# A change to a kernel

A Trainium2 kernel in raw Bass. Each change is traced through the code before it is run; then its result is given, and at the end why.

## The inputs

The reference program's inputs, by name, type and shape:

~~~text
L0_attn_x: float32 [1, 2048, 512]
L0_attn_w_qkv: float32 [1536, 512]
L0_attn_b_qkv: float32 [1536]
L0_attn_w_out: float32 [512, 512]
L0_attn_b_out: float32 [512]
L0_ffn_gate_W_packed: int32 [4096, 256]
L0_ffn_gate_scales: float32 [4096, 16]
L0_ffn_up_W_packed: int32 [4096, 256]
L0_ffn_up_scales: float32 [4096, 16]
L0_ffn_down_W_packed: int32 [512, 2048]
L0_ffn_down_scales: float32 [512, 128]
~~~

## The kernel

This version passes the check below. Parts that the changes do not touch are left out, as marked.

~~~python
from contextlib import ExitStack
import concourse.bass as bass
from concourse import mybir
ALU = mybir.AluOpType
ACT = mybir.ActivationFunctionType
AX = mybir.AxisListType
F32 = mybir.dt.float32
F32R = mybir.dt.float32r
F16 = mybir.dt.float16
BF16 = mybir.dt.bfloat16
I32 = mybir.dt.int32
P = 128
TOKENS = 2048
D = 512
KT = D // P
TB = 512
NTB = TOKENS // TB
# ... lines 18 to 25 left out
HEADS = 16
HD = D // HEADS
TT = TOKENS // P
VCOLS = HD + 1
LANE = 64
SM_SCALE = 1.0 / float(HD) ** 0.5
EPS = 1e-5
CODE = 2.0 ** 14
GELU_A = 0.044715
GELU_C = 0.7978845608028654
FFN_BACK = CODE * CODE * CODE * 0.25
MASKED = -1e30
def f32(ap):
    return ap.bitcast(F32)
def cols(i, n):
    return slice(i * n, (i + 1) * n)
def split_products(pe, out, w_high, w_low, x_high, x_low, first, last):
# ... lines 43 to 56 stand in the diff
        self.pairs_ready = sem("pairs_ready")
        self.mean_ready = sem("mean_ready")
        self.centred_ready = sem("centred_ready")
        self.squares_ready = sem("squares_ready")
        self.square_pairs_ready = sem("square_pairs_ready")
# ... lines 62 to 67 stand in the diff
    def sum_pairs(self, engine, tb):
        if self.x_loaded is not None:
            engine.wait_ge(self.x_loaded[tb], 16)
        if tb >= 1:
            engine.wait_ge(self.mean_ready, tb)
        engine.tensor_tensor(self.pairs, self.x[:, 0:2, cols(tb, TB)], self.x[:, 2:4, cols(tb, TB)],
                             ALU.add).then_inc(self.pairs_ready, 1)
    def mean(self, pe, tb):
        if tb == 0:
            pe.wait_ge(self.constants_ready, 2)
# ... lines 78 to 80 left out
        for k in range(2):
            last = pe.matmul(self.mean_bank[tb % 2], self.averager[:], self.pairs[:, k, :],
                             start=(k == 0), stop=(k == 1))
        last.then_inc(self.mean_ready, 1)
    def centre(self, dve, tb):
        dve.wait_ge(self.mean_ready, tb + 1)
        if tb >= 2:
            dve.wait_ge(self.low_ready, KT * (tb - 1))
        dve.tensor_tensor(self.centred[tb % 2], self.x[:, :, cols(tb, TB)],
                          self.mean_bank[tb % 2].unsqueeze(1).broadcast_to([P, KT, TB]),
                          ALU.subtract).then_inc(self.centred_ready, 1)
    def square(self, act, tb):
        act.wait_ge(self.centred_ready, tb + 1)
        if tb >= 1:
            act.wait_ge(self.variance_ready, tb)
        for k in range(KT):
            act.activation(self.squares[:, k, :], self.centred[tb % 2][:, k, :], ACT.Square)\
               .then_inc(self.squares_ready, 1)
    def sum_square_pairs(self, dve, tb):
        dve.wait_ge(self.squares_ready, KT * (tb + 1))
        dve.tensor_tensor(self.squares[:, 0:2, :], self.squares[:, 0:2, :], self.squares[:, 2:4, :],
                          ALU.add).then_inc(self.square_pairs_ready, 1)
# ... lines 103 to 125 stand in the diff
            act.activation(self.x_high[:, k, cols(tb, TB)], self.centred[tb % 2][:, k, :], ACT.Copy)\
               .then_inc(self.high_ready, 1)
    def low(self, pool, tb):
        for k in range(KT):
            pool.wait_ge(self.high_ready, KT * tb + k + 1)
            pool.tensor_tensor(self.x_low[:, k, cols(tb, TB)], self.centred[tb % 2][:, k, :],
                               f32(self.x_high[:, k, cols(tb, TB)]), ALU.subtract).then_inc(self.low_ready, 1)
def ffn(nc, tag, x, bank, packed, scales, x_in, x_out):
    with ExitStack() as ctx:
        def sb(name, shape, dtype):
            return ctx.enter_context(nc.sbuf_tensor(f"{tag}_{name}", shape, dtype))
        def sem(name):
            return ctx.enter_context(nc.semaphore(f"{tag}_{name}"))
        x_high = sb("x_high", [P, KT, TOKENS], F32R)
        x_low = sb("x_low", [P, KT, TOKENS], F32R)
# ... lines 141 to 144 left out
        with ExitStack() as overlaid:
            def norm_sb(name, shape):
                return overlaid.enter_context(nc.sbuf_tensor(f"{tag}_{name}", shape, F32))
            centred0 = norm_sb("centred0", [P, KT, TB])
            squares = norm_sb("squares", [P, KT, TB])
            pairs = norm_sb("pairs", [P, 2, TB])
        w_high, w_low = [None, None], [None, None]
        for s in (1, 0):
            w_high[s] = sb(f"w_high{s}", [P, 2, NPIECE, PIECE], F32R)
            w_low[s] = sb(f"w_low{s}", [P, 2, NPIECE, PIECE], F32R)
# ... lines 155 to 161 stand in the diff
        gate_bank, up_bank, down_bank = bank[0:2], bank[2:4], bank[4:8]
        square = [gelu[:, n, :] for n in range(2)]
        cubic = [gelu[:, 2 + n, :] for n in range(2)]
# ... lines 165 to 171 stand in the diff
        weight_ready = sem("weight_ready")
        w_high_ready = sem("w_high_ready")
        w_low_ready = sem("w_low_ready")
        gate_up_ready = sem("gate_up_ready")
        square_ready = sem("gate_square_ready")
        cubic_ready = sem("cubic_ready")
        tanh_ready = sem("tanh_ready")
        gated_ready = sem("gated_ready")
        product_ready = sem("product_ready")
# ... lines 181 to 185 left out
        block = ctx.enter_context(nc.Block())
        @block.sync
        def _(sp):
# ... lines 189 to 193 left out
            if x_in is not None:
                sp.dma_start(x[:, :, cols(0, TB)], x_in[:, :, cols(0, TB)]).then_inc(x_loaded[0], 16)
            for piece in range(NPIECE):
                load_words(0, piece)
            if x_in is not None:
                for tb in range(1, NTB):
                    sp.dma_start(x[:, :, cols(tb, TB)], x_in[:, :, cols(tb, TB)]).then_inc(x_loaded[tb], 16)
# ... lines 201 to 204 left out
            if x_out is not None:
                for tb in range(NTB):
                    for k in range(KT):
                        st = NTB * (NGROUP - 1) + tb
                        sp.wait_ge(down_free, KT * st + KT + k + 1)
                        sp.dma_start(x_out[:, k, cols(tb, TB)], x[:, k, cols(tb, TB)]).then_inc(stored, 16)
                sp.wait_ge(stored, 16 * NTB * KT)
        @block.tensor
        def _(pe):
            def gate_up_tile(gg, s, tb, m, first=False, norm=False):
                if not first:
                    pe.wait_ge(product_ready, 16 * gg + (8 * s + 2 * tb + m - 1))
                for out, piece in ((gate_bank[m], GATE), (up_bank[m], UP)):
                    if m == 0 and tb == 0:
                        pe.wait_ge(w_low_ready, 6 * gg + (3 * s + piece + 1))
                    for k in range(KT):
# ... lines 221 to 223 left out
                        w = slice(c * GROUP + m * P, c * GROUP + (m + 1) * P)
                        last = split_products(
                            pe, out, w_high[s][:, b, piece, w], w_low[s][:, b, piece, w],
                            x_high[:, k, cols(tb, TB)], x_low[:, k, cols(tb, TB)],
                            k == 0, k == KT - 1)
                last.then_inc(gate_up_ready, 1)
# ... lines 230 to 232 left out
            def down(gg, s, tb):
# ... lines 234 to 236 left out
                for k in range(KT):
                    pe.wait_ge(down_free, 32 * gg + (16 * s + 4 * tb + k + 1))
                    for m in range(2):
                        last = split_products(
                            pe, down_bank[k], w_high[s][:, m, DOWN, cols(k, P)],
                            w_low[s][:, m, DOWN, cols(k, P)],
                            inner[:, tb % 2, m, 0, :], inner[:, tb % 2, m, 1, :], m == 0, m == 1)
                    last.then_inc(down_ready, 1)
            def group(gg, s, last_group):
                for tb in range(NTB):
                    if tb < NTB - 1:
                        gate_up(gg, s, tb + 1)
                    elif not last_group:
                        gate_up(gg + s, 1 - s, 0)
                    down(gg, s, tb)
            n.mean(pe, 0)
# ... lines 253 to 267 stand in the diff
            gate_up(0, 0, 3, norm=True)
            down(0, 0, 2)
            gate_up(0, 1, 0)
            down(0, 0, 3)
            group(0, 1, False)
            with pe.Fori(1, NGROUP // 2 - 1) as gg:
                group(gg, 0, False)
                group(gg, 1, False)
            group(NGROUP // 2 - 1, 0, False)
            group(NGROUP // 2 - 1, 1, True)
        @block.vector
        def _(dve):
            def unpack(gg, s, piece, first=False):
# ... lines 281 to 299 left out
                dve.tensor_tensor(weight[:, q % 2, :, :], halves,
                                  word_scales[:, piece, :].unsqueeze(1).broadcast_to([P, 2, PIECE]),
                                  ALU.mult).then_inc(weight_ready, 1)
            def gelu_tiles(gg, s, tb, tiles=range(2), first=False):
                for m in tiles:
                    i = 8 * s + 2 * tb + m
                    dve.wait_ge(square_ready, 16 * gg + (i + 1))
                    dve.scalar_tensor_tensor(out=cubic[m], in0=square[m], scalar=1.0 / GELU_A,
                                             in1=gate_bank[m], op0=ALU.add, op1=ALU.mult)\
                       .then_inc(cubic_ready, 1)
                    dve.wait_ge(tanh_ready, 16 * gg + (i + 1))
                    dve.scalar_tensor_tensor(out=cubic[m], in0=square[m], scalar=1.0,
                                             in1=gate_bank[m], op0=ALU.add, op1=ALU.mult)\
                       .then_inc(gated_ready, 1)
                    dve.wait_ge(gated_ready, 16 * gg + (i + 1))
                    if not first:
                        dve.wait_ge(inner_low_ready, 16 * gg + (i - 1))
                    dve.tensor_tensor(product[m], cubic[m], up_bank[m], ALU.mult)\
                       .then_inc(product_ready, 1)
            def add_down(gg, s, tb):
                for k in range(KT):
                    dve.wait_ge(down_ready, 32 * gg + (16 * s + 4 * tb + k + 1))
                    dve.scalar_tensor_tensor(out=x[:, k, cols(tb, TB)], in0=down_bank[k],
                                             scalar=FFN_BACK, in1=x[:, k, cols(tb, TB)],
                                             op0=ALU.mult, op1=ALU.add).then_inc(down_free, 1)
            def group(gg, s, last_group):
                for tb in range(NTB):
                    if tb < NTB - 1:
                        gelu_tiles(gg, s, tb + 1)
                    elif not last_group:
                        gelu_tiles(gg + s, 1 - s, 0)
# ... lines 331 to 359 stand in the diff
            unpack(0, 1, GATE)
            unpack(0, 1, UP)
            gelu_tiles(0, 0, 3)
            add_down(0, 0, 2)
            unpack(0, 1, DOWN)
            gelu_tiles(0, 1, 0)
            add_down(0, 0, 3)
            group(0, 1, False)
# ... lines 368 to 373 left out
        def _(act):
# ... lines 375 to 379 left out
            def gelu_tiles(gg, s, tb, tiles=range(2), after_down=None):
                for m in tiles:
                    i = 8 * s + 2 * tb + m
                    act.wait_ge(gate_up_ready, 16 * gg + (i + 1))
                    act.activation(square[m], gate_bank[m], ACT.Square, scale=CODE).then_inc(square_ready, 1)
                    act.wait_ge(cubic_ready, 16 * gg + (i + 1))
                    act.activation(square[m], cubic[m], ACT.Tanh, scale=GELU_C * GELU_A * CODE)\
                       .then_inc(tanh_ready, 1)
                    act.wait_ge(product_ready, 16 * gg + (i + 1))
                    if after_down is not None:
                        act.wait_ge(down_ready, KT * (after_down + 1))
                    act.activation(inner[:, tb % 2, m, 0, :], product[m], ACT.Copy).then_inc(inner_high_ready, 1)
            def group(gg, s, last_group):
                for tb in range(NTB):
                    if tb < NTB - 1:
                        gelu_tiles(gg, s, tb + 1)
                    elif not last_group:
                        gelu_tiles(gg + s, 1 - s, 0)
                    if tb < NPIECE and not last_group:
                        weight_high(gg + s, 1 - s, tb)
            act.wait_ge(n.constants_ready, 2)
# ... lines 401 to 410 left out
            gelu_tiles(0, 0, 0)
# ... lines 412 to 414 left out
            gelu_tiles(0, 0, 1)
            n.standard_deviation(act, 3)
            n.high(act, 3)
            gelu_tiles(0, 0, 2, after_down=0)
            act.wait_ge(n.low_ready, KT * NTB)
            weight_high(0, 1, GATE)
            weight_high(0, 1, UP)
            gelu_tiles(0, 0, 3)
            weight_high(0, 1, DOWN)
            gelu_tiles(0, 1, 0)
# ... lines 425 to 431 left out
        def _(pool):
# ... lines 433 to 437 left out
            def gelu_tiles(gg, s, tb):
                for m in range(2):
                    pool.wait_ge(inner_high_ready, 16 * gg + (8 * s + 2 * tb + m + 1))
                    pool.tensor_tensor(inner[:, tb % 2, m, 1, :], product[m],
                                       f32(inner[:, tb % 2, m, 0, :]), ALU.subtract)\
                        .then_inc(inner_low_ready, 1)
            def group(gg, s, last_group):
                for tb in range(NTB):
                    if tb < NTB - 1:
                        gelu_tiles(gg, s, tb + 1)
                    elif not last_group:
                        gelu_tiles(gg + s, 1 - s, 0)
# ... lines 450 to 458 left out
            gelu_tiles(0, 0, 0)
            weight_low(0, 0, DOWN)
            n.low(pool, 2)
            gelu_tiles(0, 0, 1)
            n.low(pool, 3)
            gelu_tiles(0, 0, 2)
            weight_low(0, 1, GATE)
            weight_low(0, 1, UP)
            gelu_tiles(0, 0, 3)
            weight_low(0, 1, DOWN)
            gelu_tiles(0, 1, 0)
# ... lines 470 to 475 left out
def tiles_of_block(b):
# ... lines 477 to 479 left out
    spread = [kt for j in range(4) for kt in (2 * j, 2 * j + 1, diagonal[j])]
    return spread + list(range(8, 4 * b))
# ... lines 482 to 521 left out
class Heads:
    STACK = 3 * HD
    ROWS = STACK + 2
    LOAD = 7 * 16
    def __init__(self, nc, ctx, max_bank, qk_parts, v_parts):
        def sb(name, shape, dtype):
            return ctx.enter_context(nc.sbuf_tensor(name, shape, dtype))
        def sem(name):
            return ctx.enter_context(nc.semaphore(name))
        self.queries, self.keys, self.values = [], [], []
        with ExitStack() as overlaid:
            self.norm_centred = overlaid.enter_context(nc.sbuf_tensor("qkv_centred", [P, 2, KT, TB], F32))
            self.norm_pairs = overlaid.enter_context(nc.sbuf_tensor("qkv_pairs", [P, 2, TB], F32))
        self.add_slot(nc, ctx)
        self.max_bank, self.qk_parts, self.v_parts = max_bank, qk_parts, v_parts
        self.chunk_max = sb("chunk_max", [P, 2, 4, NTB], F32)
        self.minus_max = sb("minus_max", [P, 2, 4], F32)
        self.max_parts = sb("max_parts", [P, 2, 4, 2], F32R)
        self.ident = sb("ident", [P, P], F32)
        self.ident_r = sb("ident_r", [P, P], F32R)
        self.ident_b = sb("ident_b", [P, P], BF16)
        self.key_mask = sb("key_mask", [P, P], F32)
        self.query_mask = sb("query_mask", [P, TB], F32)
        self.masked = sb("masked", [P, 2, TB], F32)
        self.token = sb("token", [P, len(DIAGONAL)], F32)
        self.key_mask_b = sb("key_mask_b", [P, P], BF16)
        with ExitStack() as overlaid:
            self.wv = overlaid.enter_context(nc.sbuf_tensor("wv", [P, KT, D], F32))
            self.wv_high = overlaid.enter_context(nc.sbuf_tensor("wv_high", [P, KT, D], F32R))
            self.wv_low = overlaid.enter_context(nc.sbuf_tensor("wv_low", [P, KT, D], F32R))
        self.add_slot(nc, ctx)
        self.filled = sem("filled")
        self.constants_ready = sem("heads_constants_ready")
        self.loaded = [sem(f"head_loaded{i}") for i in range(3)]
        self.max_scores_ready = sem("max_scores_ready")
        self.max_taken = sem("max_taken")
        self.max_steps = sem("max_steps")
        self.max_parts_ready = sem("max_parts_ready")
        self.rows_in_bank = sem("rows_in_bank")
        self.rows_ready = sem("rows_ready")
    def add_slot(self, nc, ctx):
        i = len(self.queries)
        self.queries.append(ctx.enter_context(nc.sbuf_tensor(f"queries{i}", [self.ROWS, TOKENS], F32R)))
        self.keys.append(ctx.enter_context(nc.sbuf_tensor(f"keys{i}", [self.ROWS, TOKENS], F32R)))
        self.values.append(ctx.enter_context(nc.sbuf_tensor(f"values{i}", [P, TT, LANE], F32)))
    def fill_ones(self, engine, i):
        engine.memset(f32(self.keys[i][self.STACK:self.ROWS, :]), 1.0).then_inc(self.constants_ready, 1)
        engine.memset(self.values[i][:, :, HD:LANE], 1.0).then_inc(self.constants_ready, 1)
    def load(self, sp, h, i):
        for part, row in ((0, 0), (1, HD), (0, 2 * HD)):
            sp.dma_start(f32(self.queries[i][row:row + HD, :]),
                         self.qk_parts[part, bass.ds(h * HD, HD), :]).then_inc(self.loaded[i], 16)
        for part, row in ((0, 0), (0, HD), (1, 2 * HD)):
            sp.dma_start(f32(self.keys[i][row:row + HD, :]),
                         self.qk_parts[part, bass.ds(h * HD + D, HD), :]).then_inc(self.loaded[i], 16)
        sp.dma_start(self.values[i][:, :, 0:HD],
                     self.v_parts[bass.ds(h, 1)].rearrange("o p t c -> (o p) t c")).then_inc(self.loaded[i], 16)
    def wait_for_max_bank(self, pe, hp, s, item):
        before = place_of(s, item) - MAX_BANKS
# ... lines 581 to 585 left out
        else:
            pe.wait_ge(self.rows_ready, 12 * hp + (NTB * s + RANK[j] + 1))
    def max_chunk(self, pe, hp, s, m):
# ... lines 589 to 595 left out
        last = pe.matmul(out[:, 0:width], self.queries[i][0:self.STACK, cols(qt, P)],
                         self.keys[i][0:self.STACK, c * TB:c * TB + width], start=True, stop=True,
                         skip_group_check=True)
        last.then_inc(self.max_scores_ready, 1)
    def rows(self, pe, hp, s, b, alone=False):
# ... lines 601 to 603 left out
        for j in range(4):
            last = pe.matmul(self.max_bank[max_bank_of(s, ("rows", b))][0:2, cols(j, P)],
                             self.max_parts[:, b % 2, j, :], self.ident_r[:],
                             start=True, stop=True, skip_group_check=True)
        last.then_inc(self.rows_in_bank, 1)
    def take_max(self, dve, hp, s, m):
# ... lines 610 to 616 left out
        else:
# ... lines 618 to 623 left out
            dve.tensor_tensor_reduce(out=self.masked[:, d % 2, 0:width], in0=scores, in1=self.query_mask[:, TB - width:TB],
                                     scale=1.0, scalar=MASKED, op0=ALU.add, op1=ALU.max,
# ... lines 626 to 638 left out
    def store_rows(self, act, hp, s, b):
        act.wait_ge(self.rows_in_bank, 12 * hp + (4 * s + RANK[b] + 1))
        act.activation(self.queries[s % 3][self.STACK:self.ROWS, cols(b, TB)],
                       self.max_bank[max_bank_of(s, ("rows", b))][0:2, :], ACT.Copy).then_inc(self.rows_ready, 1)
FIRST_MAXIMA = 2 * NTB + 7
LEFT_TO_LAST = 3
def head_items_after(ep, s, tb):
    steps = 2 * KT * NTB - FIRST_MAXIMA
    i = 2 * NTB * ep + NTB * s + tb - FIRST_MAXIMA
# ... lines 648 to 651 left out
def project_in(nc, x, bank, w_v, b_v, w_qk, b_qk, qk_parts, v_parts, heads):
    with ExitStack() as ctx:
        def sb(name, shape, dtype):
            return ctx.enter_context(nc.sbuf_tensor(name, shape, dtype))
        def sem(name):
            return ctx.enter_context(nc.semaphore(name))
        ITEM_BANKS = 4
        NTILES = 2 * KT
        wt_high, wt_low = [None, None], [None, None]
        for s in (1, 0):
            wt_high[s] = sb(f"wt_high{s}", [P, KT, P], F32R)
            wt_low[s] = sb(f"wt_low{s}", [P, KT, P], F32R)
# ... lines 664 to 670 stand in the diff
        wt = sb("wt", [P, NTILES, KT, P], F32)
        v_bias = sb("v_bias", [P, D], F32)
        qk_bias = sb("qk_bias", [P, NTILES], F32)
# ... lines 674 to 680 stand in the diff
        wv_high_ready = sem("wv_high_ready")
        wv_low_ready = sem("wv_low_ready")
        wt_high_ready = sem("wt_high_ready")
        wt_low_ready = sem("wt_low_ready")
        item_ready = sem("item_ready")
        full_ready = sem("full_ready")
        part_high_ready = sem("part_high_ready")
        part_low_ready = sem("part_low_ready")
        stored = [sem(f"parts_stored{s}") for s in range(ITEM_BANKS)]
        block = ctx.enter_context(nc.Block())
        @block.sync
        def _(sp):
# ... lines 693 to 696 left out
            for tt in range(TT):
                sp.wait_ge(full_ready, tt + 1)
                sp.dma_start(v_parts[:, :, tt, :].rearrange("h p c -> p h c"),
                             f32(parts[:, tt % ITEM_BANKS, 0, :]).rearrange("p (h c) -> p h c", c=HD))\
                  .then_inc(stored[tt % ITEM_BANKS], 16)
            def store_tile(ep, s, tb):
                sp.wait_ge(part_low_ready, 8 * ep + (4 * s + tb + 1))
                sp.dma_start(
                    qk_parts[:, bass.ds(P * ep + s * D, P), cols(tb, TB)].rearrange("l e t -> e l t"),
                    f32(parts[:, tb])).then_inc(stored[tb], 16)
            for s in range(2):
                for tb in range(NTB):
                    store_tile(0, s, tb)
            for i in range(ITEM_BANKS):
                sp.wait_ge(stored[i], 16 * (TT + 2 * NTB) // ITEM_BANKS)
            heads.load(sp, 0, 0)
            for s in range(2):
                for tb in range(NTB):
                    store_tile(1, s, tb)
            heads.load(sp, 1, 1)
            with sp.Fori(2, NTILES // 2) as ep:
                for s in range(2):
                    for tb in range(NTB):
                        store_tile(ep, s, tb)
            for s in range(ITEM_BANKS):
                sp.wait_ge(stored[s], 16 * (TT + NTILES * NTB) // ITEM_BANKS)
        @block.tensor
        def _(pe):
            def value_items(tts):
                for tt in tts:
                    tb, token_tile = divmod(tt, NTB)
                    if tt >= ITEM_BANKS:
                        pe.wait_ge(full_ready, tt - ITEM_BANKS + 1)
                    for k in range(KT):
                        if token_tile == 0:
                            pe.wait_ge(n.low_ready, KT * tb + k + 1)
                        pe.matmul(bank[tt % ITEM_BANKS], x_high[:, k, cols(tt, P)], wv_high[:, k, :],
                                  start=(k == 0), stop=False)
                        pe.matmul(bank[tt % ITEM_BANKS], x_low[:, k, cols(tt, P)], wv_high[:, k, :],
                                  start=False, stop=False)
                        last = pe.matmul(bank[tt % ITEM_BANKS], x_high[:, k, cols(tt, P)], wv_low[:, k, :],
                                         start=False, stop=(k == KT - 1))
                    last.then_inc(item_ready, 1)
            n.mean(pe, 0)
# ... lines 741 to 755 stand in the diff
                    for tb in range(NTB):
                        pe.wait_ge(full_ready, 8 * ep + (TT + 4 * s + tb - ITEM_BANKS + 1))
                        for k in range(KT):
                            last = split_products(pe, bank[tb], wt_high[s][:, k, :], wt_low[s][:, k, :],
                                                  x_high[:, k, cols(tb, TB)], x_low[:, k, cols(tb, TB)],
                                                  k == 0, k == KT - 1)
                        last.then_inc(item_ready, 1)
                        for kind, j in head_items_after(ep, s, tb):
                            if kind == "chunk":
                                if j == 0:
                                    pe.wait_ge(heads.constants_ready, 7)
                                heads.max_chunk(pe, 0, 0, j)
                            else:
# ... lines 769 to 776 stand in the diff
                    if tt >= ITEM_BANKS:
                        dve.wait_ge(stored[tt % ITEM_BANKS], 16 * (tt // ITEM_BANKS))
                    dve.tensor_tensor(f32(parts[:, tt % ITEM_BANKS, 0, :]), bank[tt % ITEM_BANKS], v_bias[:],
                                      ALU.add)\
                       .then_inc(full_ready, 1)
            n.sum_pairs(dve, 0)
# ... lines 783 to 802 stand in the diff
            dve.tensor_copy(heads.ident_r[:], heads.ident[:]).then_inc(heads.constants_ready, 1)
            dve.tensor_copy(heads.ident_b[:], heads.ident[:]).then_inc(heads.constants_ready, 1)
            dve.tensor_copy(heads.key_mask_b[:], heads.key_mask[:]).then_inc(heads.constants_ready, 1)
            for ep in range(NTILES // 2):
                for s in range(2):
                    for tb in range(NTB):
                        i = TT + 4 * s + tb
                        dve.wait_ge(item_ready, 8 * ep + (i + 1))
                        if 8 * ep + 4 * s + tb >= 2:
                            dve.wait_ge(part_low_ready, 8 * ep + (4 * s + tb - 1))
                        dve.tensor_scalar(full[:, tb % 2, :], bank[tb],
# ... lines 814 to 821 left out
        def _(act):
            def tile_high(ep, s):
                act.wait_ge(item_ready, 8 * ep + (TT + 4 * (s - 1)))
                act.activation(wt_high[s][:], wt[:, bass.ds(2 * ep + s, 1), :, :].rearrange("p o k c -> p (o k) c"),
                               ACT.Copy).then_inc(wt_high_ready, 1)
            def pair(ep, last_pair):
                for s in range(2):
                    if not (last_pair and s == 1):
                        tile_high(ep + s, 1 - s)
                    for tb in range(NTB):
                        i = TT + 4 * s + tb
# ... lines 833 to 839 left out
            act.wait_ge(n.constants_ready, 2)
# ... lines 841 to 859 left out
        def _(pool):
# ... lines 861 to 866 left out
            def pair(ep, last_pair):
                for s in range(2):
                    if not (last_pair and s == 1):
                        tile_low(ep + s, 1 - s)
                    for tb in range(NTB):
# ... lines 872 to 898 left out
HPT = P // HD
# ... lines 900 to 916 left out
class OutProjection:
    def __init__(self, nc, ctx):
        def sb(name, shape, dtype):
            return ctx.enter_context(nc.sbuf_tensor(name, shape, dtype))
        def sem(name):
            return ctx.enter_context(nc.semaphore(name))
        self.wo_high = sb("wo_high", [P, KT, D], F32R)
        with ExitStack() as overlaid:
            self.wo = overlaid.enter_context(nc.sbuf_tensor("wo", [P, KT, D], F32))
        self.wo_low = sb("wo_low", [P, KT, D], F32R)
        self.out_bias = sb("out_bias", [P, KT], F32)
        self.inverse_all = sb("inverse_all", [P, HEADS * TOKENS // P], F32)
        with ExitStack() as overlaid:
            self.from_heads = overlaid.enter_context(nc.sbuf_tensor("from_heads", [P, UNITS, TB], F32))
        self.normed_low = sb("normed_low", [P, UNITS, TB], F32R)
        self.normed_high = sb("normed_high", [P, UNITS, TB], F32R)
        self.inverse = sb("inverse", [P, UNITS, TB], F32)
        self.last_inverse = sb("last_inverse", [P, TB], F32)
        self.wo_loaded = sem("wo_loaded")
        self.bias_loaded = sem("out_bias_loaded")
        self.wo_high_ready = sem("wo_high_ready")
        self.wo_low_ready = sem("wo_low_ready")
        self.sums_loaded = sem("sums_loaded")
        self.inverse_ready = sem("inverse_ready")
        self.inverse_stored = sem("inverse_stored")
        self.unit_loaded = [sem(f"unit_loaded{i}") for i in range(UNITS)]
        self.scaled = sem("scaled")
        self.last_inverse_ready = sem("last_inverse_ready")
        self.scaled_high = sem("scaled_high")
        self.scaled_low = sem("scaled_low")
        self.tile_done = sem("out_tile_done")
        self.x_updated = sem("x_updated")
# ... lines 949 to 952 left out
    def rows(self, n):
        return P - HD if STEPS[n][1] == LATE_K else P
def load_from_heads(queue, o, o_heads, n):
    b, k = STEPS[n]
    queue.dma_start(o.from_heads[0:o.rows(n), n % UNITS, :], o_heads[k * P:k * P + o.rows(n), cols(b, TB)])\
         .then_inc(o.unit_loaded[n % UNITS], 16)
def load_inverse(queue, o, inverses, n):
    b, k = STEPS[n]
    heads = o.rows(n) // HD
    queue.dma_start(o.inverse[0:o.rows(n), n % UNITS, :],
                    inverses[k * HPT:k * HPT + heads, cols(b, TB)].unsqueeze(1).broadcast_to([heads, HD, TB]))\
# ... lines 964 to 968 left out
def attention(nc, x, bank, o_heads, sums, inverses, w_out, b_out, heads, o):
    with ExitStack() as ctx:
        def sb(name, shape, dtype):
            return ctx.enter_context(nc.sbuf_tensor(name, shape, dtype))
        def sem(name):
            return ctx.enter_context(nc.semaphore(name))
        heads.add_slot(nc, ctx)
# ... lines 976 to 979 left out
        score_bank, out_bank = bank[0:SCORE_BANKS], bank[SCORE_BANKS]
# ... lines 981 to 985 left out
        block = ctx.enter_context(nc.Block())
        @block.sync
        def _(sp):
            def store(h0, s, outs=range(len(OUTS))):
                for e in outs:
                    sp.wait_ge(out_free, 3 * h0 + (3 * s + e + 1 + 3))
                    for b in OUTS[e]:
                        row = LANE_OF[b] * LANE
                        sp.dma_start(o_heads[bass.ds(h0 * HD + s * HD, HD), cols(b, TB)],
                                     heads_out[row:row + HD, e // 2, :]).then_inc(out_stored[e], 16)
                        sp.dma_start(sums[bass.ds(h0 + s, 1), cols(b, TB)],
                                     heads_out[row + HD:row + VCOLS, e // 2, :]).then_inc(out_stored[e], 16)
# ... lines 998 to 1030 left out
        def _(pe):
            def score_bank_of(s, u):
                return score_bank[(SLOTS * s + u) % SCORE_BANKS]
            def scores(hp, s, u, first=False):
                b, kt = TILES[ORDER[u]]
                i = s % 3
                if u in FIRST_SCORE:
                    pe.wait_ge(heads.rows_ready, 12 * hp + (4 * s + RANK[b] + 1))
                    if s == 2 and u == 0:
                        pe.wait_ge(heads.constants_ready, 9)
# ... lines 1041 to 1044 left out
                last = pe.matmul(score_bank_of(s, u)[:, 0:width], keys[i][0:ROWS, cols(kt, P)],
                                 queries[i][0:ROWS, q0:q0 + width], start=True, stop=(kt < 4 * b),
                                 skip_group_check=True)
                if kt < 4 * b:
                    last.then_inc(scores_ready, 1)
# ... lines 1050 to 1053 left out
            def with_values(hp, s, t, columns=VCOLS):
# ... lines 1055 to 1062 left out
                last = pe.matmul(out_bank[row:row + columns, off:TB], values[i][:, kt, 0:columns],
                                 probs[:, (SLOTS * s + t) % RING, 0:TB - off], start=(t in FIRST_OF_BLOCK),
                                 stop=(t in LAST_OF_BLOCK), skip_group_check=True)
                if t in OUT_DONE:
                    last.then_inc(out_ready, 1)
# ... lines 1068 to 1082 left out
            def project(n):
# ... lines 1084 to 1087 left out
                if n == 0:
                    pe.wait_ge(o.wo_low_ready, 1)
                    pe.wait_ge(heads.max_taken, SLOTS * HEADS)
                    pe.wait_ge(heads.rows_ready, NTB * HEADS)
                for f in range(KT):
                    if first and g >= 1 and g != 6:
                        pe.wait_ge(o.x_updated, KT * (5 if g == 7 else g - 1) + f + 1)
                    split_products(pe, bank[f if g == 6 else 4 + f], o.wo_high[:, k, cols(f, P)],
                                   o.wo_low[:, k, cols(f, P)], o.normed_high[:, n % UNITS, :],
# ... lines 1097 to 1124 left out
        def _(dve):
# ... lines 1126 to 1131 left out
            def scale(n):
                unit = n % UNITS
                dve.wait_ge(o.unit_loaded[unit], 32 * (n // UNITS + 1))
                tile = o.from_heads[0:o.rows(n), unit, :]
                dve.tensor_tensor(tile, tile, o.inverse[0:o.rows(n), unit, :], ALU.mult).then_inc(o.scaled, 1)
            def last_head_out(b):
# ... lines 1138 to 1141 left out
                dve.reciprocal(o.last_inverse[row:row + HD, :], heads_out[row + HD:row + LANE, e // 2, :])\
                   .then_inc(o.last_inverse_ready, 1)
                dve.wait_ge(o.last_inverse_ready, LAST_HEAD_OUT.index(b) + 1)
                dve.tensor_tensor(o.from_heads[P - HD:P, n % UNITS, :], heads_out[row:row + HD, e // 2, :],
                                  o.last_inverse[row:row + HD, :], ALU.mult).then_inc(o.scaled, 1)
            def update(g):
# ... lines 1148 to 1151 left out
                for f in range(KT):
                    dve.wait_ge(o.tile_done, KT * n + f + 1)
                    tile = x[:, f, cols(b, TB)]
                    product = bank[f if g == 6 else 4 + f]
# ... lines 1156 to 1160 left out
            def invert(hs, moved):
                tile, _ = o.inverse_tile(hs)
                dve.wait_ge(o.sums_loaded, 16 * moved)
                dve.reciprocal(tile, tile).then_inc(o.inverse_ready, 1)
# ... lines 1165 to 1169 left out
            invert(EARLY_HEADS, 1)
            head(HEADS // 3 - 1, 2)
            for n in range(6):
                scale(n)
            invert(LATE_HEADS, 2)
            scale(6)
            scale(7)
            update(0)
            scale(8)
            scale(9)
            last_head_out(2)
            update(1)
            scale(10)
            scale(11)
            scale(12)
            last_head_out(3)
            scale(13)
            update(2)
            update(3)
            scale(14)
            scale(15)
# ... lines 1191 to 1197 left out
        def _(act):
            def exps(hp, s, u):
# ... lines 1200 to 1203 left out
                act.activation(probs[:, (SLOTS * s + t) % RING, 0:width], score_bank[(SLOTS * s + u) % SCORE_BANKS][:, 0:width],
                               ACT.Exp, scale=SM_SCALE).then_inc(probs_ready, 1)
            def take_out(hp, s, e, columns=VCOLS):
                act.wait_ge(out_ready, 9 * hp + (3 * s + e + 1))
                act.wait_ge(out_stored[e], 96 * len(OUTS[e]) * hp + 32 * len(OUTS[e]) * (s + 1))
                rows = slice(min(LANE_OF[b] for b in OUTS[e]) * LANE, max(LANE_OF[b] for b in OUTS[e]) * LANE + columns)
# ... lines 1210 to 1257 left out
def attend(nc, x, bank, w_v, b_v, w_qk, b_qk, w_out, b_out, qk_parts, v_parts, o_heads, sums, inverses):
    with ExitStack() as ctx:
        heads = Heads(nc, ctx, bank[4:8], qk_parts, v_parts)
        project_in(nc, x, bank, w_v, b_v, w_qk, b_qk, qk_parts, v_parts, heads)
        o = OutProjection(nc, ctx)
        attention(nc, x, bank, o_heads, sums, inverses, w_out, b_out, heads, o)
def build(nc, x_in, packed, scales, w_v, b_v, w_qk, b_qk, w_out, b_out, out):
    def scratch(name, shape):
        return nc.dram_tensor(name, shape, F32, kind="Internal").ap()
    qk_parts = scratch("qk_parts", (2, 2 * D, TOKENS))
    v_parts = scratch("v_parts", (HEADS, P, TT, HD))
    o_heads = scratch("o_heads", (D, TOKENS))
    sums = scratch("sums", (HEADS, TOKENS))
    inverses = scratch("inverses", (HEADS, TOKENS))
    with ExitStack() as ctx:
        x = ctx.enter_context(nc.sbuf_tensor("x", [P, KT, TOKENS], F32))
        psum = ctx.enter_context(nc.psum_tensor("psum", [P, 8, TB], F32))
        bank = [psum[:, i, :] for i in range(8)]
        ffn(nc, "ffn1", x, bank, packed, scales, x_in, None)
        attend(nc, x, bank, w_v, b_v, w_qk, b_qk, w_out, b_out, qk_parts, v_parts, o_heads, sums, inverses)
        ffn(nc, "ffn2", x, bank, packed, scales, None, out)
def laid_out(L0_attn_x, L0_attn_w_qkv, L0_attn_b_qkv, L0_attn_w_out, L0_attn_b_out,
# ... lines 1280 to 1290 left out
    def out_features(w):
        return w.reshape(w.shape[0], 2, P, 2).transpose(0, 1, 3, 2).reshape(w.shape[0], D)
# ... lines 1293 to 1301 left out
    arrays = {
# ... lines 1303 to 1305 left out
        "w_v": w_qkv[:, :, 2 * D:],
        "b_v": b_qkv[2 * D:].reshape(1, D),
        "w_qk": w_qkv[:, :, :2 * D].reshape(P, KT, 2, KT, P).transpose(3, 2, 0, 1, 4).reshape(2 * KT, P, KT, P),
        "b_qk": b_qkv[:2 * D].reshape(2, KT, P).transpose(2, 1, 0).reshape(P, 2 * KT),
        "w_out": out_features(np.asarray(L0_attn_w_out).T).reshape(KT, P, D).transpose(1, 0, 2),
        "b_out": out_features(np.asarray(L0_attn_b_out).reshape(1, D)).reshape(KT, P).T,
    }
    return {name: np.ascontiguousarray(a) for name, a in arrays.items()}
def kernel(**inputs):
# ... lines 1315 to 1325 left out
    return np.ascontiguousarray(y.reshape(1, TOKENS, D))
~~~

## The check

Each version is built for the chip and then run in the instruction-level simulator with its race detector on. The run must end, and the outputs must be finite and agree with the reference within bounds. A version can fail by a data race, a semaphore race, a deadlock, NaN or inf, wrong values, a read of memory that it has not written, or a refusal by the build. The simulator fills memory that was never written with NaN and refuses most reads of bytes that still belong to an earlier tile.

## Change 1, to the kernel above

~~~diff
--- before.py
+++ after.py
@@ -43,14 +43,17 @@
     pe.matmul(out, w_high, x_high, start=first, stop=False, skip_group_check=True)
     pe.matmul(out, w_high, x_low, start=False, stop=False, skip_group_check=True)
     return pe.matmul(out, w_low, x_high, start=False, stop=last, skip_group_check=True)
+QUARTERS = TB // P
+def quarter(j):
+    return slice(j * HD, (j + 1) * HD)
 class Norm:
-    def __init__(self, nc, ctx, tag, x, x_high, x_low, centred, squares, pairs, std, averager, eps,
+    def __init__(self, nc, ctx, tag, x, x_high, x_low, centred, squares, pairs, std, averager, spreaders, eps,
                  mean_bank, var_bank, x_loaded):
         def sem(name):
             return ctx.enter_context(nc.semaphore(f"{tag}_{name}"))
         self.x, self.x_high, self.x_low = x, x_high, x_low
         self.centred, self.squares, self.pairs, self.std = centred, squares, pairs, std
-        self.averager, self.eps = averager, eps
+        self.averager, self.spreaders, self.eps = averager, spreaders, eps
         self.mean_bank, self.var_bank = mean_bank, var_bank
         self.x_loaded = x_loaded
         self.constants_ready = sem("constants_ready")
@@ -62,6 +65,7 @@
         self.variance_ready = sem("variance_ready")
         self.std_ready = sem("std_ready")
         self.rstd_ready = sem("rstd_ready")
+        self.spread_ready = sem("spread_ready")
         self.normed_ready = sem("normed_ready")
         self.high_ready = sem("high_ready")
         self.low_ready = sem("low_ready")
@@ -103,23 +107,41 @@
     def variance(self, pe, tb):
         pe.wait_ge(self.square_pairs_ready, tb + 1)
         if tb >= 2:
-            pe.wait_ge(self.std_ready, tb - 1)
+            pe.wait_ge(self.normed_ready, KT * (tb - 1))
         for k in range(2):
             last = pe.matmul(self.var_bank[tb % 2], self.averager[:], self.squares[:, k, :],
                              start=(k == 0), stop=(k == 1))
         last.then_inc(self.variance_ready, 1)
+    def constants(self, dve):
+        dve.memset(self.averager[:], 1.0 / D).then_inc(self.constants_ready, 1)
+        dve.memset(self.eps[:], EPS).then_inc(self.constants_ready, 1)
+        dve.memset(self.spreaders[:], 0.0).then_inc(self.constants_ready, 1)
+        dve.wait_ge(self.constants_ready, 3)
+        for j in range(QUARTERS):
+            dve.memset(self.spreaders[j * HD:j * HD + 1, j, :], 1.0).then_inc(self.constants_ready, 1)
     def standard_deviation(self, act, tb):
         act.wait_ge(self.variance_ready, tb + 1)
         if tb >= 1:
-            act.wait_ge(self.normed_ready, KT * tb)
-        act.activation(self.std[:], self.var_bank[tb % 2], ACT.Sqrt, bias=self.eps[:]).then_inc(self.std_ready, 1)
+            act.wait_ge(self.spread_ready, tb)
+        for j in range(QUARTERS):
+            act.activation(self.std[quarter(j), :], self.var_bank[tb % 2][quarter(j), cols(j, P)], ACT.Sqrt,
+                           bias=self.eps[quarter(j), :]).then_inc(self.std_ready, 1)
+    def invert(self, dve, tb):
+        dve.wait_ge(self.std_ready, QUARTERS * (tb + 1))
+        dve.reciprocal(self.std[:], self.std[:]).then_inc(self.rstd_ready, 1)
+    def spread(self, pe, tb):
+        if tb == 0:
+            pe.wait_ge(self.constants_ready, 3 + QUARTERS)
+        pe.wait_ge(self.rstd_ready, tb + 1)
+        for j in range(QUARTERS):
+            last = pe.matmul(self.var_bank[tb % 2][:, cols(j, P)], self.spreaders[:, j, :], self.std[:],
+                             start=True, stop=True)
+        last.then_inc(self.spread_ready, 1)
     def scale(self, dve, tb):
-        dve.wait_ge(self.std_ready, tb + 1)
-        dve.reciprocal(self.std[:], self.std[:]).then_inc(self.rstd_ready, 1)
-        dve.wait_ge(self.rstd_ready, tb + 1)
+        dve.wait_ge(self.spread_ready, tb + 1)
         for k in range(KT):
             tile = self.centred[tb % 2][:, k, :]
-            dve.tensor_tensor(tile, tile, self.std[:], ALU.mult).then_inc(self.normed_ready, 1)
+            dve.tensor_tensor(tile, tile, self.var_bank[tb % 2], ALU.mult).then_inc(self.normed_ready, 1)
     def high(self, act, tb):
         for k in range(KT):
             act.wait_ge(self.normed_ready, KT * tb + k + 1)
@@ -155,7 +177,8 @@
         gelu = sb("gelu", [P, 6, TB], F32)
         inner = sb("inner", [P, 2, 2, 2, TB], F32R)
         centred1 = sb("centred1", [P, KT, TB], F32)
-        std = sb("std", [P, TB], F32)
+        std = sb("std", [P, P], F32)
+        spreaders = sb("spreaders", [P, QUARTERS, P], F32)
         averager = sb("averager", [P, P], F32)
         eps = sb("eps", [P, 1], F32)
         signal = sb("signal", [P, 1], F32)
@@ -165,7 +188,7 @@
         product = [gelu[:, 4 + n, :] for n in range(2)]
         x_loaded = [sem(f"x_loaded{tb}") for tb in range(NTB)] if x_in is not None else None
         n = Norm(nc, ctx, tag, x, x_high, x_low, [centred0[:, :, :], centred1[:, :, :]],
-                 squares[:, :, :], pairs[:, :, :], std, averager, eps,
+                 squares[:, :, :], pairs[:, :, :], std, averager, spreaders, eps,
                  down_bank[0:2], down_bank[2:4], x_loaded)
         words_loaded = [sem(f"words_loaded{p}") for p in range(NPIECE)]
         nibbles_ready = sem("nibbles_ready")
@@ -253,15 +276,19 @@
             n.mean(pe, 1)
             n.variance(pe, 0)
             n.mean(pe, 2)
+            n.spread(pe, 0)
             n.variance(pe, 1)
             gate_up_tile(0, 0, 0, 0, first=True, norm=True)
+            n.spread(pe, 1)
             n.mean(pe, 3)
             gate_up_tile(0, 0, 0, 1, first=True)
             n.variance(pe, 2)
             gate_up_tile(0, 0, 1, 0, norm=True)
+            n.spread(pe, 2)
             gate_up_tile(0, 0, 1, 1)
             gate_up_tile(0, 0, 2, 0, norm=True)
             n.variance(pe, 3)
+            n.spread(pe, 3)
             gate_up_tile(0, 0, 2, 1)
             down(0, 0, 0)
             down(0, 0, 1)
@@ -331,29 +358,32 @@
                     if tb < NPIECE and not last_group:
                         unpack(gg + s, 1 - s, tb)
                     add_down(gg, s, tb)
-            dve.memset(averager[:], 1.0 / D).then_inc(n.constants_ready, 1)
-            dve.memset(eps[:], EPS).then_inc(n.constants_ready, 1)
+            n.constants(dve)
             n.sum_pairs(dve, 0)
             unpack(0, 0, GATE, first=True)
             n.centre(dve, 0)
             unpack(0, 0, UP, first=True)
             n.sum_square_pairs(dve, 0)
+            n.invert(dve, 0)
             n.centre(dve, 1)
             n.scale(dve, 0)
             n.sum_square_pairs(dve, 1)
             unpack(0, 0, DOWN)
+            n.invert(dve, 1)
+            n.centre(dve, 2)
             n.scale(dve, 1)
-            n.centre(dve, 2)
             n.sum_square_pairs(dve, 2)
             gelu_tiles(0, 0, 0, first=True)
             n.centre(dve, 3)
+            n.invert(dve, 2)
+            gelu_tiles(0, 0, 1, [0])
             n.scale(dve, 2)
-            gelu_tiles(0, 0, 1, [0])
             n.sum_square_pairs(dve, 3)
             gelu_tiles(0, 0, 1, [1])
-            dve.wait_ge(n.std_ready, NTB)
+            n.invert(dve, 3)
+            n.scale(dve, 3)
+            dve.wait_ge(n.normed_ready, KT * NTB)
             dve.memset(signal[:], 0.0).then_inc(down_free, KT)
-            n.scale(dve, 3)
             add_down(0, 0, 0)
             gelu_tiles(0, 0, 2)
             add_down(0, 0, 1)
@@ -664,7 +694,8 @@
         x_high = sb("qkv_x_high", [P, KT, TOKENS], F32R)
         x_low = sb("qkv_x_low", [P, KT, TOKENS], F32R)
         squares = sb("qkv_squares", [P, KT, TB], F32)
-        std = sb("qkv_std", [P, TB], F32)
+        std = sb("qkv_std", [P, P], F32)
+        spreaders = sb("qkv_spreaders", [P, QUARTERS, P], F32)
         averager = sb("qkv_averager", [P, P], F32)
         eps = sb("qkv_eps", [P, 1], F32)
         wv, wv_high, wv_low = heads.wv, heads.wv_high, heads.wv_low
@@ -674,7 +705,7 @@
         full = sb("full", [P, 2, TB], F32)
         parts = sb("parts", [P, ITEM_BANKS, 2, TB], F32R)
         n = Norm(nc, ctx, "qkv", x, x_high, x_low, [heads.norm_centred[:, tb, :, :] for tb in range(2)],
-                 squares, heads.norm_pairs[:], std, averager, eps, bank[4:6], bank[6:8], None)
+                 squares, heads.norm_pairs[:], std, averager, spreaders, eps, bank[4:6], bank[6:8], None)
         wv_loaded = sem("wv_loaded")
         bias_loaded = sem("bias_loaded")
         wt_loaded = sem("wt_loaded")
@@ -741,15 +772,22 @@
             n.mean(pe, 1)
             n.variance(pe, 0)
             n.mean(pe, 2)
+            n.spread(pe, 0)
             n.variance(pe, 1)
             pe.wait_ge(wv_low_ready, 1)
-            value_items(range(0, 2))
+            value_items(range(0, 1))
+            n.spread(pe, 1)
+            value_items(range(1, 2))
             n.mean(pe, 3)
             value_items(range(2, 4))
             n.variance(pe, 2)
-            value_items(range(4, 8))
+            value_items(range(4, 5))
+            n.spread(pe, 2)
+            value_items(range(5, 8))
             n.variance(pe, 3)
-            value_items(range(8, TT))
+            value_items(range(8, 9))
+            n.spread(pe, 3)
+            value_items(range(9, TT))
             for ep in range(NTILES // 2):
                 for s in range(2):
                     pe.wait_ge(wt_low_ready, 2 * ep + (s + 1))
@@ -769,8 +807,7 @@
                                 heads.rows(pe, 0, 0, j)
         @block.vector
         def _(dve):
-            dve.memset(averager[:], 1.0 / D).then_inc(n.constants_ready, 1)
-            dve.memset(eps[:], EPS).then_inc(n.constants_ready, 1)
+            n.constants(dve)
             def value_items(tts):
                 for tt in tts:
                     dve.wait_ge(item_ready, tt + 1)
@@ -783,20 +820,27 @@
             n.centre(dve, 0)
             n.sum_square_pairs(dve, 0)
             n.centre(dve, 1)
+            n.invert(dve, 0)
             n.scale(dve, 0)
             n.sum_square_pairs(dve, 1)
-            n.scale(dve, 1)
+            n.invert(dve, 1)
             n.centre(dve, 2)
             dve.wait_ge(bias_loaded, 32)
-            value_items(range(0, 3))
+            value_items(range(0, 1))
+            n.scale(dve, 1)
+            value_items(range(1, 3))
             n.sum_square_pairs(dve, 2)
             value_items(range(3, 4))
             n.centre(dve, 3)
+            n.invert(dve, 2)
+            value_items(range(4, 5))
             n.scale(dve, 2)
             n.sum_square_pairs(dve, 3)
-            value_items(range(4, 8))
+            value_items(range(5, 8))
+            n.invert(dve, 3)
+            value_items(range(8, 9))
             n.scale(dve, 3)
-            value_items(range(8, TT))
+            value_items(range(9, TT))
             heads.fill_ones(dve, 0)
             heads.fill_ones(dve, 1)
             dve.wait_ge(heads.filled, 6)
~~~

### Trace

1. The hunks, in the diff's order.
- Norm gains `quarter(j)`, `QUARTERS` (512/128 = 4), the operand `spreaders` and the semaphore `spread_ready`.
- `variance` now waits on `normed_ready` instead of `std_ready`.
- `constants` (DVE) makes 7 increments of `constants_ready`.
- `standard_deviation` makes 4 Sqrts of [32,128] into `std`, with 4 increments, and waits on `spread_ready`.
- `invert` (DVE), `spread` (PE, into `var_bank[tb % 2]`) and `scale` (reading that bank) replace the old `scale`.
- ffn: `std` becomes [P,128] and `spreaders` is [P,4,128].
- ffn PE: four `spread` calls are added.
- ffn DVE: `invert` calls are added, `centre(2)` goes before `scale(1)`, `scale(2)` goes after `gelu_tiles(0, 0, 1, [0])`, and the `down_free` signal goes after `scale(3)`.
- project_in: the same buffers, the PE spreads between value items, and the DVE order with `value_items` split. No hunk touches the ACT or Pool streams.

2. Values of the new scheme. HD = 512/16 = 32, so the quarters start at partitions 0, 32, 64 and 96. `std[quarter(j), :]` takes bank columns 128j..128j+127, so the four Sqrts cover all 128 partitions × 128 columns. `spreaders[j*HD, j, :]` is 1 and the rest is 0. With out = lhsT.T @ rhs, column 128j+n of every output partition is `std[32j, n]`, the reciprocal for token 128j+n. The numbers are right, and no unwritten row enters the contraction.

3. Are the constants ordered? The zero memset is increment 3, and DVE waits for 3 before the memsets of ones. PE waits for 3+4 = 7 before the first spread. ACT and `mean` wait for 2, which covers `averager` and `eps`, the first two on the strictly FIFO DVE queue. This closes.

4. Can two engines meet in a var bank? `spread(tb)` waits `rstd_ready` ≥ tb+1. `invert` waited `std_ready` ≥ 4(tb+1), so all four ACT reads are finished. `scale` waits `spread_ready` ≥ tb+1. `variance(2)` waits `normed_ready` ≥ 4, so `scale(0)` is finished with bank 0. `variance(3)` waits for 8, so `scale(1)` is finished with bank 1. The four spread matmuls write disjoint columns, each with start=True. The Trainium skill's PSUM page says such a start clears bits and not data, so earlier quarters stay and nothing accumulates. ACT rewrites `std` only at `spread_ready` ≥ tb, after the PE reads. The banks and `std` are ordered.

5. Does the first down matmul overwrite a bank still read by `scale(3)`? The signal's memset follows `dve.wait_ge(n.normed_ready, KT * NTB)`, which is 16, reached only after the four multiplies of `scale(3)`. Its +4 then opens `down(0,0,0)`. This closes.

6. Operands: DVE multiplies an SBUF tile by one PSUM tensor, which gives one PSUM input. ACT reads PSUM and writes SBUF, both in the same quadrant. The matmul operands are F32, as in `mean`. The outputs are 128 fp32 columns inside one bank. Space per partition in each norm: `std` shrinks from 2048 to 512 bytes and `spreaders` adds 2048, a growth of 512 bytes, which is small.

7. Progress of the ffn start, middle part. The DVE order is now:
- `gelu_tiles(0, 0, 0, first=True)`
- `n.centre(dve, 3)`
- `n.invert(dve, 2)`
- `gelu_tiles(0, 0, 1, [0])`
- `n.scale(dve, 2)`

The DVE gelu call has i = 8·0 + 2·1 + 0 = 2, so its first line `dve.wait_ge(square_ready, 16 * gg + (i + 1))` needs 3. `square_ready` is incremented by ACT's `gelu_tiles`: the tb = 0 call gives 2, and the third comes from ACT's `gelu_tiles(0, 0, 1)` at m = 0.

8. Does ACT reach that call without `scale(2)`? The printed ACT lines are `gelu_tiles(0, 0, 0)`, three lines left out, then consecutively `gelu_tiles(0, 0, 1)`, `n.standard_deviation(act, 3)`, `n.high(act, 3)`. The place of `n.high(act, 2)` is left out, but printed lines bound it. `low(2)` on Pool stands before Pool's `gelu_tiles(0, 0, 1)` and waits `high_ready` ≥ 9 to 12. Pool's tile i = 2 must give `inner_low_ready` before later DVE products can proceed. Highs 0 and 1 give only 8, and `high(3)` is the next printed high, after `standard_deviation(3)`.

9. Could `high(2)` stand after the printed `high(3)`? `standard_deviation(3)` needs `variance(3)`, which PE issues after `gate_up_tile(0, 0, 2, 0, norm=True)`. That tile reads `x_high` and `x_low` of block 2, the output of `high(2)` and `low(2)`. A `high(2)` behind `standard_deviation(3)` would leave the passing kernel with unwritten operands or a stall. It must therefore precede `standard_deviation(3)`, and as the two printed lines are adjacent, it precedes ACT's `gelu_tiles(0, 0, 1)`. A count agrees: four squares, three deviations, three highs and three weight pieces make 13 calls, and 10 + 3 lines are left out.

10. Follow the wait. `high(2)` begins with `act.wait_ge(self.normed_ready, KT * tb + k + 1)`, which is 9. `normed_ready` is incremented only in `scale`: blocks 0 and 1 give 8. The ninth is the first multiply of `scale(2)`, now behind DVE's `gelu_tiles(0, 0, 1, [0])`. DVE holds at `square_ready` ≥ 3 with value 2, and ACT holds at `normed_ready` ≥ 9 with value 8. Each queue is in order, so neither passes its wait. Before the change `scale(2)` stood ahead of that gelu tile, so the circle was open.

11. Can anything else release the circle? PE can run `gate_up_tile(0, 0, 1, 0)` and `spread(2)`: `invert(2)` precedes the stuck DVE call, and `standard_deviation(2)` must precede `high(2)`. Neither raises `square_ready` or `normed_ready`. Pool waits on `high_ready` 9. Nothing releases it.

12. The qkv norm, briefly. DVE's `value_items(range(4, 5))` before `scale(2)` needs PE's item 4, which stands before PE's `spread(2)` and takes x block 1, normalised by `scale(1)`. `value_items(range(8, 9))` needs block 2, after `scale(2)`. The ACT lines there are left out. The printed orders show no circle, and the run ends earlier.

13. Forecast: the bank accesses, constants and values hold. The certain failure is the ACT and DVE circle in the first ffn, which does not depend on timing. It rests on `high(2)` preceding ACT's block 1 gelu, which the printed data flow forces. A hang is expected, with no earlier race or wrong read visible.

Verdict before the run: it deadlocks (chance of passing: 4 in 100).

### Result

The version deadlocked.

~~~text
DeadlockException: Deadlock detected!
simulate(): machine quiescent with 30 timeline(s) still parked — deadlock:
  core 0 I-13453: parked on SemWait { wait: SyncWait { sync_type: semaphore, id: 121, ant_name: Some("ffn1_weight_ready"), wait_mode: sem_ge_reg, wait_value: None, wait_reg: Some("SP_tmp_69") }, receive_overhead_ns: 0 }
  core 0 I-2303: parked on SemWait { wait: SyncWait { sync_type: semaphore, id: 125, ant_name: Some("ffn1_gate_square_ready"), wait_mode: sem_ge_imm, wait_value: Some(3), wait_reg: None }, receive_overhead_ns: 7 }
  core 0 I-260: parked on SemWait { wait: SyncWait { sync_type: semaphore, id: 129, ant_name: Some("ffn1_product_ready"), wait_mode: sem_ge_imm, wait_value: Some(3), wait_reg: None }, receive_overhead_ns: 12 }
  core 0 I-3266: parked on SemWait { wait: SyncWait { sync_type: semaphore, id: 114, ant_name: Some("ffn1_normed_ready"), wait_mode: sem_ge_imm, wait_value: Some(9), wait_reg: None }, receive_overhead_ns: 8 }
[cut]
~~~

## Trying a fix

Step 10 found this circle: ffn1_gate_square_ready at 3 is DVE's gelu wait, ffn1_normed_ready at 9 is ACT's high(2), and ffn1_product_ready at 3 is PE's gate_up_tile(0, 0, 2, 0) behind them. scale(2) must precede DVE's tile. The message is cut.

~~~diff
--- before.py
+++ after.py
@@ -377,6 +377,6 @@
             n.centre(dve, 3)
             n.invert(dve, 2)
+            n.scale(dve, 2)
             gelu_tiles(0, 0, 1, [0])
-            n.scale(dve, 2)
             n.sum_square_pairs(dve, 3)
             gelu_tiles(0, 0, 1, [1])
~~~

scale(2) now needs only spread(2). PE reaches that after gate_up_tile(0, 0, 1, 0), whose product_ready count is 1, already given by block 0. ACT then receives normed_ready 9 and the third square. Buffers and counts stay unchanged. The main risk is a second circle in project_in, where spread(1) now stands behind wv_low_ready and item 0 while the ACT and Pool orders are left out; a pass is still the likelier result. Chance of passing: 77 in 100.

The patched version passed the check.

The pass, in the simulator and not on a chip, confirms that moving `scale(2)` opens the circle and that no second circle stands in `project_in`. It does not test the hunks singly. The patch cures the fault and gives up only the placing of the gelu tile between `invert(2)` and `scale(2)`; the rest of the change stays. The forecast's "ACT then receives normed_ready 9 and the third square" is wrong in part: ACT itself issues that square.

## Why change 1 failed

The deciding rule comes from the code: an increment cannot be queued behind a wait that needs it. Before the change, `scale(2)` stood ahead of the block 1 gelu tile, which protected these lines. The Trainium skill's hang page names an unsatisfiable set of semaphore waits as a cause of hangs, and its PSUM page makes both engine queues strict FIFO. A chip would therefore hang too (not run).

The trace in hindsight. The forecast was right, by the real cause. Step 10 decided it. The message prints the awaited values; the 8 and the 2 that the semaphores hold come from the code.

Step 1 has one false statement: "No hunk touches the ACT or Pool streams". `standard_deviation` runs on ACT and now issues `QUARTERS` = 4 activations and increments per block instead of one. Step 1 itself lists that change, and the result does not rest on it.

Steps 8 and 9 rested on left-out ACT lines, bounding the place of `high(2)` by data flow and a count of 13 calls (10 + 3 lines). ACT's parked wait settles that doubt. PE's parked wait confirms step 11's claim that PE gets past `spread(2)`. Step 12's qkv order is supported by the patched version, which ran to its end in the simulator.

To carry over. When a producer call such as `scale(2)` is moved behind another call on an in-order engine, list every wait of the call that now stands ahead and check whether the increments it needs depend, directly or through other engines, on the moved call's increments.
